# A change to a kernel

A Trainium2 kernel in raw Bass. Each change is traced through the code before it is run; then its result is given, and at the end why.

## The inputs

The reference program's inputs, by name, type and shape:

~~~text
x: float32 [8, 512, 256]
ctx_1024: float32 [8, 1024, 256]
mask_BxSxS2_bk0: bool [8, 512, 1024]
L0_xattn_w_q: float32 [256, 256]
L0_xattn_w_k: float32 [256, 256]
L0_xattn_w_v: float32 [256, 256]
L0_xattn_w_o: float32 [256, 256]
L0_ffn_w_router: float32 [256]
L0_ffn_W_qkv: float32 [768, 256]
L0_ffn_W_out: float32 [256, 256]
L0_ffn_g1: float32 [256]
L0_ffn_g2: float32 [256]
L0_ffn_W1: float32 [682, 256]
L0_ffn_W2: float32 [682, 256]
L0_ffn_W3: float32 [256, 682]
~~~

## The kernel

This version passes the check below. Parts that the changes do not touch are left out, as marked.

~~~python
from contextlib import ExitStack
import concourse.bass as bass
from concourse import mybir
P = 128
B = 8
S = 512
SK = 1024
D = 256
H = 16
HD = D // H
KC = D // P
QT = S // P
KT = SK // P
M2 = 2
H8 = H // M2
G = 4
HG = H // G
NPAIR = 6
K_PART = [0, 0, 0, 1, 1, 2]
Q_PART = [0, 1, 2, 0, 1, 0]
K_RUNS = [(0, 0, 3, 1), (1, 3, 2, 1), (2, 5, 1, 1)]
Q_RUNS = [(0, 0, 2, 3), (0, 5, 1, 1), (1, 1, 2, 3), (2, 2, 1, 1)]
N_RUNS = len(K_RUNS) + len(Q_RUNS)
ROW_MASK = NPAIR * HD
ROW_MAX = ROW_MASK + 1
ROWS = ROW_MAX + 3
CAP = 128
DFF = 682
FT = 6
BIG = 2.0 ** 30
SAFE = 60.0
LN_EPS = 1e-5
RMS_EPS = 1e-6
# ... lines 34 to 37 left out
ALU = mybir.AluOpType
ACT = mybir.ActivationFunctionType
AX = mybir.AxisListType
def take(eng, sem, n=1):
    eng.wait_ge(sem, n)
    eng.sem_inc(sem, -n)
def program(nc, io, out):
    dram = lambda name, shape, dt: nc.dram_tensor(name, shape, dt, kind="Internal").ap()
# ... lines 46 to 49 left out
    with ExitStack() as top:
        sb = lambda name, shape, dt=F32: top.enter_context(nc.sbuf_tensor(name, shape, dt))
        bank = [top.enter_context(nc.psum_tensor(f"bank{i}", [P, 512], F32)) for i in range(4, 8)]
        pair_bank = [top.enter_context(nc.psum_tensor(f"pair_bank{i}", [P, 2, 512], F32)) for i in range(2)]
# ... lines 54 to 61 left out
def project_phase(nc, top, io, ks_dram, qs_dram, v_dram, banks, ident, flags, flags_i, ones3):
    with ExitStack() as ctx:
        sb = lambda name, shape, dt=F32: ctx.enter_context(nc.sbuf_tensor(name, shape, dt))
        sem = lambda name: top.enter_context(nc.semaphore(name))
# ... lines 66 to 116 left out
        USE = {"k00": 0, "k01": 1, "k10": 2, "k11": 3, "v0": 4, "v1": 5, "v2": 6, "v3": 7,
# ... lines 118 to 120 left out
        tile_free = lambda kind, m, half: bank_free[USE[f"q{m}" if kind == "q" else f"k{m}{half}"]]
        def part(i, kind, m, half, j):
            return parts_q[i][m][:, j, :] if kind == "q" else parts_k[i][m][:, j, half * 512:(half + 1) * 512]
        block = ctx.enter_context(nc.Block())
        @block.sync
        def _(sp):
            def weights(w, src, s):
                sp.dma_start(w[:], src.rearrange("(c p) n -> p c n", p=P)).then_inc(s, 16)
            def load(b, i):
                take(sp, ctx_free)
                sp.dma_start(ctx_sb[i][:], io["ctxT"][b].rearrange("(c p) k -> p c k", p=P)).then_inc(ctx_in[i], 16)
                take(sp, x_free)
                sp.dma_start(x_sb[i][:], io["x"][b].rearrange("(t p) d -> p t d", p=P)).then_inc(x_in[i], 16)
                take(sp, mask_free)
                sp.dma_start(mask_u8[i][:], io["mask"][b].rearrange("(t p) k -> p t k", p=P)).then_inc(mask_in[i], 16)
            def store_parts(b, i, m, parts, dst, runs):
                blocks = dst[b, m, 0:ROW_MASK].rearrange("(r d) h k -> (d h) r k", d=HD)
                for j, r0, n, step in runs:
                    src = parts[:, j, :].unsqueeze(1)
                    sp.dma_start(blocks[:, r0:r0 + (n - 1) * step + 1:step, :],
                                 src.broadcast_to([P, n, src.shape[2]])).then_inc(parts_stored[i], 16)
# ... lines 142 to 172 left out
        def _(pool):
# ... lines 174 to 178 left out
            pool.drain()
            nc.gpsimd.affine_select(out=ident[:], in_=ident[:], compare_op=ALU.not_equal, fill=1.0, base=0,
                                    pattern=[[-1, P]], channel_multiplier=1)
            for d in range(HD):
                last = nc.gpsimd.affine_select(out=block_of[:], in_=block_of[:], compare_op=ALU.not_equal, fill=1.0,
                                               base=-H8 * d, pattern=[[-1, H8]], channel_multiplier=1)
                pool.drain()
            pool.drain().then_inc(const_ready, 1)
            nc.gpsimd.memset(zeros_bf[:], 0.0).then_inc(zeros_ready, 1)
            nc.gpsimd.memset(ones3[:], 1.0)
            with pool.Fori(0, B // 2) as bb:
                for i in range(2):
# ... lines 191 to 194 left out
                    for n, (kind, m, half) in enumerate(qk_tiles):
                        take(pool, mid_ready)
                        nc.gpsimd.tensor_tensor(part(i, kind, m, half, 2), rest[n % 3][:], part(i, kind, m, half, 1),
                                                ALU.subtract).then_inc(rest_used, 1)
                        pool.drain().then_inc(k_parts_ready if kind == "k" else q_parts_ready, 1)
        @block.scalar
        def _(act):
            with act.Fori(0, B // 2) as bb:
                for i in range(2):
                    def head_part(n):
                        kind, m, half = qk_tiles[n]
                        take(act, qk_ready)
                        nc.scalar.activation(part(i, kind, m, half, 0), tile_bank(kind, m, half), ACT.Copy
                                             ).then_inc(head_part_ready, 1)
                    def middle_part(n):
                        kind, m, half = qk_tiles[n]
                        take(act, rest_ready)
                        nc.scalar.activation(part(i, kind, m, half, 1), rest[n % 3][:], ACT.Copy).then_inc(mid_ready, 1)
                    def mask_sum(t):
                        nc.scalar.activation(mask_bf[:, t], mask_u8[i][:, t], ACT.Copy, accum_out=masked[:, t:t + 1])
# ... lines 215 to 247 left out
        def _(dve):
# ... lines 249 to 259 left out
            with dve.Fori(0, B // 2) as bb:
                for i in range(2):
# ... lines 262 to 269 left out
                    def rest_and_max(n):
                        kind, m, half = qk_tiles[n]
                        take(dve, head_part_ready)
                        take(dve, rest_used)
                        nc.vector.tensor_tensor(rest[n % 3][:], tile_bank(kind, m, half), part(i, kind, m, half, 0),
                                                ALU.subtract).then_inc(rest_ready, 1)
                        nc.vector.tensor_reduce(absmax[:, n:n + 1], tile_bank(kind, m, half), op=ALU.max, axis=AX.X,
                                                apply_absolute_value=True).then_inc(tile_free(kind, m, half), 1)
                    for n in range(4):
                        rest_and_max(n)
# ... lines 280 to 328 left out
        def _(pe):
            pe.wait_ge(wk_in, 16)
            def use_bank(name):
                take(pe, bank_free[USE[name]])
                return banks[USE[name]]
            with pe.Fori(0, B // 2) as bb:
                for i in range(2):
                    def project(kind, m, half):
                        w, src = (wq, xnT) if kind == "q" else (wk, ctx_sb[i])
                        dst = use_bank(f"q{m}" if kind == "q" else f"k{m}{half}")
                        for kc in range(KC):
                            last = nc.tensor.matmul(dst, w[:, kc, m * P:(m + 1) * P],
                                                    src[:, kc, half * 512:(half + 1) * 512],
                                                    start=(kc == 0), stop=(kc == KC - 1))
                        last.then_inc(qk_ready, 1)
# ... lines 344 to 380 left out
            nc.tensor.matmul(banks[7][0:B * M2, 0:H8], ab[:].rearrange("p b m -> p (b m)"), block_of[:],
                             start=True, stop=True).then_inc(bound_ready, 1)
            take(pe, bound_sb)
            nc.tensor.transpose(banks[7][0:1, 0:B * M2], bound[:], ident[0:B * M2, 0:B * M2]).then_inc(bound_t_ready, 1)
def maximum_phase(nc, top, io, ks_dram, qs_dram, mask_dram, pair_bank, bank, ident, flags_i):
    with ExitStack() as ctx:
        sb = lambda name, shape, dt=F32: ctx.enter_context(nc.sbuf_tensor(name, shape, dt))
        sem = lambda name: top.enter_context(nc.semaphore(name))
# ... lines 389 to 397 left out
        rest = sb("max_rest", [H8, S])
        parts = sb("max_parts", [H8, 3, S], BF16)
        mask_in, mask_done, mask_stored = sem("mmask_in"), sem("mmask_done"), sem("mmask_stored")
        mask_ready, mask_used = sem("mmask_ready"), sem("mmask_used")
# ... lines 402 to 408 left out
        def _(sp):
            general = sp.value_load(flags_i[0:1, 0:1], min_val=0, max_val=1)
            with sp.If(general == 1):
                with sp.Fori(0, B) as b:
# ... lines 413 to 415 left out
                    for m in range(M2):
                        sp.dma_start(ks[0:ROW_MAX], ks_dram[b, m, 0:ROW_MAX]).then_inc(qk_in, 16)
                        sp.dma_start(qs[0:ROW_MAX], qs_dram[b, m, 0:ROW_MAX]).then_inc(qk_in, 16)
                        take(sp, parts_ready)
                        sp.dma_start(qs_dram[b, m, ROW_MAX:ROWS].rearrange("r h k -> h r k"), parts[:]
                                     ).then_inc(parts_stored, 16)
                        take(sp, parts_stored, 16)
                    take(sp, mask_stored, 16)
        @block.vector
        def _(dve):
            general = dve.value_load(flags_i[0:1, 0:1], min_val=0, max_val=1)
            with dve.If(general == 1):
# ... lines 428 to 430 left out
                with dve.Fori(0, B) as b:
# ... lines 432 to 442 left out
                    for m in range(M2):
                        for h in range(H8):
                            for t in range(QT):
                                i = t % 2
                                take(dve, s_ready[i])
                                nc.vector.tensor_reduce(neg_max[:, t, h:h + 1], pair_bank[i][:], op=ALU.max, axis=AX.XY,
                                                        negate=True).then_inc(s_read[i], 1)
                        dve.drain().then_inc(neg_ready, 1)
                        take(dve, negT_ready)
                        neg_t = bank[0][0:H8, :]
                        nc.vector.tensor_copy(parts[:, 0], neg_t)
                        dve.drain()
                        nc.vector.tensor_tensor(rest[:], neg_t, parts[:, 0], ALU.subtract)
                        dve.drain()
                        nc.vector.tensor_copy(parts[:, 1], rest[:])
                        dve.drain()
                        nc.vector.tensor_tensor(parts[:, 2], rest[:], parts[:, 1], ALU.subtract)
                        dve.drain().then_inc(parts_ready, 1)
        @block.tensor
        def _(pe):
            general = pe.value_load(flags_i[0:1, 0:1], min_val=0, max_val=1)
            with pe.If(general == 1):
                take(pe, lower_ready)
                with pe.Fori(0, B) as b:
                    take(pe, mask_ready)
                    for m in range(M2):
                        take(pe, qk_in, 32)
                        for h in range(H8):
                            for t in range(QT):
                                i = t % 2
                                take(pe, s_read[i])
                                for e in range(2):
                                    cols = slice(e * 512, (e + 1) * 512)
                                    nc.tensor.matmul(pair_bank[i][:, e], qs[0:ROW_MAX, h, t * P:(t + 1) * P],
                                                     ks[0:ROW_MAX, h, cols], start=True, stop=False)
                                    last = nc.tensor.matmul(pair_bank[i][:, e], lower[:], mask_fix[:, t, cols],
                                                            start=False, stop=True)
                                last.then_inc(s_ready[i], 1)
                        take(pe, neg_ready)
# ... lines 482 to 484 left out
def main_phase(nc, top, io, out, ks_dram, qs_dram, v_dram, mask_dram, pair_bank, bank, ident, flags_i, ones3):
    o_bank, misc = bank[0:2], bank[2:4]
    with ExitStack() as ctx:
        sb = lambda name, shape, dt=F32: ctx.enter_context(nc.sbuf_tensor(name, shape, dt))
        sem = lambda name: top.enter_context(nc.semaphore(name))
# ... lines 490 to 502 left out
        wout = sb("wout", [P, G, D])
        w1, w2 = (sb(n, [P, KC, FT * P]) for n in ("w1", "w2"))
        w3 = sb("w3", [P, FT, D])
        wr_b, g1_b, g2_b = (sb(n, [P, D]) for n in ("wr_b", "g1_b", "g2_b"))
        iota_r = sb("iota_r", [P, CAP])
        before = sb("before", [P, QT, S], BF16)
        block_of = sb("block_of2", [P, H8])
        causal = sb("causal", [P, CAP])
        neg_half = sb("neg_half2", [P, QT])
        x1 = sb("x1", [P, QT, D])
        y = sb("y", [P, QT, D])
        base = sb("base", [P, QT, D])
        out_sb = sb("out_sb", [P, QT, D])
        stats = sb("stats2", [P, QT, 6])
# ... lines 517 to 522 left out
        prod = den_rows[:, 0:D]
        rank = sb("rank", [P, QT])
        sel = sb("sel", [P, QT, CAP])
        sel_t = sb("sel_t", [P, S])
        x_sel = sb("x_sel", [P, D])
        x_keep = sb("x_keep", [P, D])
        ms = sb("ms", [P, 4])
        hid = sb("hid", [P, D])
        hid_t = sb("hid_t", [P, KC, CAP])
        q_t = sb("q_t", [P, KC, CAP])
        v_s = sb("v_s", [P, H, 32])
        k_block = sb("k_block", [P, M2, H8, CAP])
        p_t = k_block[:].rearrange("p m h k -> p (m h) k")
        sc = sb("sc", [P, H, CAP])
        s_max = sb("s_max", [P, H])
# ... lines 538 to 567 left out
        N_W = 1 + 1 + 4 + 1 + 1 + 2 + 3
        @block.sync
        def _(sp):
            general = sp.value_load(flags_i[0:1, 0:1], min_val=0, max_val=1)
            def load_group(b, g):
                m, h0 = g // (G // M2), (g % (G // M2)) * HG
                take(sp, group_free)
                sp.dma_start(ks[0:ROW_MAX, g], ks_dram[b, m, 0:ROW_MAX, h0:h0 + HG, :]).then_inc(group_in[g], 16)
                sp.dma_start(qs[0:ROWS, g], qs_dram[b, m, :, h0:h0 + HG, :]).then_inc(group_in[g], 16)
                if g == G - 1:
                    with sp.If(general == 1):
                        take(sp, maskfix_free)
                        sp.dma_start(mask_fix[:], mask_dram[b].rearrange("(t p) k -> p t k", p=P)).then_inc(maskfix_in, 16)
                take(sp, v_in_free)
                src = v_dram[b].rearrange("(t p) n -> p t n", p=P)[:, :, g * HG * HD:(g + 1) * HG * HD]
                sp.dma_start(v_in_sb[g % 2][:], src).then_inc(v_in[g % 2], 16)
            def compact(g):
                if g == 0:
                    take(sp, ot_free)
                take(sp, opad_ready)
                r0 = (g % 2) * HG * HD
                for j in range(HG):
                    sp.dma_start(o_t[r0 + HD * j:r0 + HD * (j + 1), g // 2], o_pad[32 * j:32 * j + HD, g]
                                 ).then_inc(ot_ready, 16)
            def load_x(b):
                take(sp, xres_free)
                sp.dma_start(x1[:], io["x"][b].rearrange("(t p) d -> p t d", p=P)).then_inc(xres_in, 16)
            def store(b):
                take(sp, out_ready)
                sp.dma_start(out[b].rearrange("(t p) d -> p t d", p=P), out_sb[:]).then_inc(out_stored, 16)
# ... lines 598 to 605 left out
            for j in range(HG):
                sp.dma_start(wout[32 * j:32 * j + HD], wout_rows[j]).then_inc(w_in, 16)
            sp.dma_start(w1[:, :, 0:DFF], io["w1T"].rearrange("(c p) n -> p c n", p=P)).then_inc(w_in, 16)
            sp.dma_start(w2[:, :, 0:DFF], io["w2T"].rearrange("(c p) n -> p c n", p=P)).then_inc(w_in, 16)
            full = DFF // P
# ... lines 611 to 640 left out
        def _(pool):
            def spread_v(g):
                take(pool, v_in[g % 2], 16)
                take(pool, va_free)
                nc.gpsimd.tensor_copy(va[:, :, g, :, 0:HD], v_in_sb[g % 2][:].rearrange("p t (h d) -> p t h d", h=HG)
                                      ).then_inc(va_ready, 1)
                pool.drain().then_inc(v_in_free, 1)
            nc.gpsimd.memset(va[:].rearrange("p t g h c -> p (t g h) c")[:, :, HD:32], 1.0)
            nc.gpsimd.memset(v_s[:, :, HD:32], 1.0)
            nc.gpsimd.memset(wout[:], 0.0)
            nc.gpsimd.memset(w1[:, :, DFF:], 0.0)
            nc.gpsimd.memset(w2[:, :, DFF:], 0.0)
            nc.gpsimd.memset(w3[:, DFF // P], 0.0)
# ... lines 654 to 659 left out
            nc.gpsimd.memset(causal[:], 0.0)
            nc.gpsimd.iota(iota_r[:], pattern=[[1, CAP]], base=0, channel_multiplier=0,
                           allow_small_or_imprecise_dtypes=True)
            pool.drain()
            for t in range(QT):
                nc.gpsimd.affine_select(out=before[:, t], in_=before[:, t], compare_op=ALU.is_gt, fill=0.0,
                                        base=t * P, pattern=[[-1, S]], channel_multiplier=1)
            nc.gpsimd.affine_select(out=block_of[:], in_=block_of[:], compare_op=ALU.is_ge, fill=0.0,
                                    base=0, pattern=[[-HD, H8]], channel_multiplier=1)
            nc.gpsimd.affine_select(out=causal[:], in_=causal[:], compare_op=ALU.is_ge, fill=-1e30,
                                    base=0, pattern=[[-1, CAP]], channel_multiplier=1)
            pool.drain()
            nc.gpsimd.affine_select(out=block_of[:], in_=block_of[:], compare_op=ALU.is_gt, fill=0.0,
                                    base=HD, pattern=[[HD, H8]], channel_multiplier=-1)
            pool.drain().then_inc(consts, 1)
            def rms(col):
                take(pool, ms_ready)
                nc.gpsimd.tensor_scalar(ms[:, col + 1:col + 2], ms[:, col:col + 1], 1.0 / D, RMS_EPS, ALU.mult, ALU.add)
                pool.drain()
                nc.gpsimd.tensor_tensor(ms[:, col:col + 1], ms[:, col + 1:col + 2], neg_half[:, 0:1], ALU.pow
                                        ).then_inc(rms_ready, 1)
            def norm():
                take(pool, var2_ready)
                nc.gpsimd.tensor_scalar(veps[:], mv[:, :, 1], LN_EPS, None, ALU.add)
                pool.drain()
                nc.gpsimd.tensor_tensor(rstd[:], veps[:], neg_half[:], ALU.pow).then_inc(rstd2_ready, 1)
            def make_base():
                take(pool, y_ready)
                take(pool, base_free)
                nc.gpsimd.tensor_tensor(base[:], x1[:], y[:], ALU.add).then_inc(base_ready, 1)
                pool.drain().then_inc(xres_free, 1)
            def batch(first, last):
                norm()
                spread_v(3)
                rms(0)
                if not first:
                    rms(2)
                if not last:
                    spread_v(0)
                    spread_v(1)
                make_base()
                if not last:
                    spread_v(2)
            for g in (2, 3, 0, 1, 2):
                spread_v(g)
            batch(first=True, last=False)
            with pool.Fori(2, B - 1) as b:
                batch(first=False, last=False)
            batch(first=False, last=True)
            norm()
            rms(0)
            rms(2)
            make_base()
            rms(2)
        def act_step(act, s):
            for pr in range(2):
                take(act, s_ready[pr])
                nc.scalar.activation(probs[s % 2][:, 2 * pr:2 * pr + 2, :], pair_bank[pr][:], ACT.Exp,
                                     scale=HD ** -0.5).then_inc(s_read[pr], 1)
        def act_ffn(act, stage):
            if stage == "selT":
                take(act, selT_ready)
                nc.scalar.activation(sel_t[:], misc[1][:], ACT.Copy).then_inc(misc_free[1], 1)
                act.drain().then_inc(selT_sb, 1)
            elif stage == "spread":
                take(act, spread_ready)
                nc.scalar.activation(all_scores[:], misc[1][:], ACT.Copy).then_inc(misc_free[1], 1)
                act.drain().then_inc(all_ready, 1)
            elif stage == "hid2T":
                take(act, hid2T_ready)
                nc.scalar.activation(hid_t[:], misc[1][:, 0:KC * CAP].rearrange("p (c k) -> p c k", c=KC), ACT.Copy
                                     ).then_inc(misc_free[1], 1)
                act.drain().then_inc(hid2T_sb, 1)
            elif stage == "hidT":
                take(act, hidT_ready)
                nc.scalar.activation(hid_t[:], misc[1][:, 0:KC * CAP].rearrange("p (c k) -> p c k", c=KC), ACT.Copy
                                     ).then_inc(misc_free[1], 1)
                act.drain().then_inc(hidT_sb, 1)
            elif stage == "qv":
                take(act, qv_ready)
                nc.scalar.activation(q_t[:], misc[1][:, 0:KC * CAP].rearrange("p (c k) -> p c k", c=KC), ACT.Copy)
                nc.scalar.activation(v_s[:, :, 0:HD], misc[1][:, D:2 * D].rearrange("p (h d) -> p h d", h=H), ACT.Copy).then_inc(misc_free[1], 1)
                act.drain().then_inc(qv_sb, 1)
            elif stage == "exp":
                take(act, scm_ready)
                nc.scalar.activation(sc[:], sc[:], ACT.Exp, scale=HD ** -0.5).then_inc(p_ready, 1)
            elif stage.startswith("pT"):
                n = int(stage[2])
                take(act, pT_ready)
                nc.scalar.activation(p_t[:, 4 * n:4 * n + 4, :], misc[n % 2][:].rearrange("p (h k) -> p h k", h=4), ACT.Copy
                                     ).then_inc(misc_free[n % 2], 1)
                if n == 3:
                    act.drain().then_inc(pT_sb, 1)
            elif stage in ("u0", "u1"):
                r = int(stage[1])
                take(act, u_ready)
                take(act, sig_used)
                nc.scalar.activation(sig[r][:], misc[0][:, 0:3 * P], ACT.Exp, scale=-1.0)
                nc.scalar.activation(up[r][:], misc[0][:, 0:3 * P], ACT.Copy).then_inc(misc_free[0], 1)
            elif stage in ("w0", "w1"):
                r = int(stage[1])
                take(act, w_ready)
                nc.scalar.activation(gate[:, 3 * r:3 * r + 3], misc[1][:, 0:3 * P].rearrange("p (f k) -> p f k", f=3),
                                     ACT.Copy).then_inc(misc_free[1], 1)
                act.drain().then_inc(sig_ready, 1)
        @block.scalar
        def _(act):
            def batch(parts):
                for s in range(G * KT):
                    act_step(act, s)
                    for part, stage, at in ACT_SLOT:
                        if at == s and part in parts:
                            act_ffn(act, stage)
            batch("")
            batch("A")
            with act.Fori(2, B) as b:
                batch("AB")
            for part, stage, at in ACT_SLOT:
                act_ffn(act, stage)
            for part, stage, at in ACT_SLOT:
                if part == "B":
                    act_ffn(act, stage)
        def normalised(dve, dst, src, free):
            nc.vector.tensor_copy(o_sb[:], src[:]).then_inc(free, 1)
            dve.drain()
            nc.vector.transpose(den[:], o_sb[:])
            dve.drain()
            nc.vector.reciprocal(inv[:], den[:].rearrange("p (c r) -> p c r", r=32)[:, :, HD])
            dve.drain()
            nc.vector.tensor_copy(den[:].rearrange("p (c r) -> p c r", r=32), inv[:].unsqueeze(2).broadcast_to([P, S // 32, 32]))
            dve.drain()
            nc.vector.transpose(den_rows[:], den[:])
            dve.drain()
            return nc.vector.tensor_tensor(dst, o_sb[:], den_rows[:], ALU.mult)
        def group_end(dve, g):
            dve.drain()
            take(dve, o_ready)
            dve.sem_inc(group_free, 1)
            dve.sem_inc(va_free, 1)
            normalised(dve, o_pad[:, g], o_bank[g % 2], o_free).then_inc(opad_ready, 1)
        def square_sum(dve, src, col):
            nc.vector.scalar_tensor_tensor(out=prod, in0=src, scalar=1.0, in1=src, op0=ALU.mult, op1=ALU.mult,
                                           accum_out=ms[:, col:col + 1])
            dve.drain().then_inc(ms_ready, 1)
        def dve_ffn(dve, stage):
            dve.drain()
            if stage == "x1":
                take(dve, xres_in, 16)
                for pr in range(2):
                    take(dve, wo_ready)
                    nc.vector.tensor_tensor(x1[:, 2 * pr:2 * pr + 2], x1[:, 2 * pr:2 * pr + 2],
                                            misc[pr][:].rearrange("p (t d) -> p t d", t=2), ALU.add
                                            ).then_inc(misc_free[pr], 1)
                    dve.drain()
                    for t in (2 * pr, 2 * pr + 1):
                        nc.vector.bn_stats(stats[:, t], x1[:, t])
                dve.sem_inc(ot_free, 1)
                dve.drain()
                for t in range(QT):
                    nc.vector.bn_aggr(mv[:, t], stats[:, t])
                dve.drain().then_inc(var2_ready, 1)
            elif stage == "y":
                take(dve, rstd2_ready)
                for t in range(QT):
                    nc.vector.tensor_scalar(y[:, t], x1[:, t], mv[:, t, 0:1], rstd[:, t:t + 1], ALU.subtract, ALU.mult)
                dve.drain().then_inc(y_ready, 1)
                for t in range(QT):
                    unused = (den, den_rows)[t // 2][:, (t % 2) * D:(t % 2 + 1) * D]
                    nc.vector.scalar_tensor_tensor(out=unused, in0=y[:, t], scalar=1.0, in1=wr_b[:], op0=ALU.mult,
                                                   op1=ALU.mult, accum_out=score[:, t:t + 1])
                dve.drain().then_inc(score_ready, 1)
            elif stage == "rank":
                take(dve, all_ready)
                for t in range(QT + 2):
# ... lines 834 to 836 left out
                    if 1 <= t <= QT:
                        nc.vector.scalar_tensor_tensor(out=ties[(t - 1) % 2][:], in0=all_scores[:],
                                                       scalar=score[:, t - 1:t], in1=ties[(t - 1) % 2][:],
                                                       op0=ALU.is_gt, op1=ALU.add, accum_out=rank[:, t - 1:t])
                    if t >= 2:
                        nc.vector.tensor_scalar(sel[:, t - 2], iota_r[:], rank[:, t - 2:t - 1], None, ALU.is_equal)
                    if t < QT + 1:
                        dve.drain()
                dve.drain().then_inc(sel_ready, 1)
            elif stage == "hid":
                take(dve, gather_ready)
                nc.vector.tensor_copy(x_sel[:], misc[1][:, 0:D]).then_inc(misc_free[1], 1)
                dve.drain()
                square_sum(dve, x_sel[:], 0)
                take(dve, rms_ready)
                nc.vector.scalar_tensor_tensor(out=hid[:], in0=x_sel[:], scalar=ms[:, 0:1], in1=g1_b[:],
                                               op0=ALU.mult, op1=ALU.mult).then_inc(hid_ready, 1)
            elif stage == "k_block":
                take(dve, k_ready)
                for m in range(M2):
                    src = misc[0][:, m * CAP:(m + 1) * CAP]
                    last = nc.vector.tensor_tensor(k_block[:, m], src.unsqueeze(1).broadcast_to([P, H8, CAP]),
                                                   block_of[:].unsqueeze(2).broadcast_to([P, H8, CAP]), ALU.mult)
                last.then_inc(misc_free[0], 1)
                dve.drain().then_inc(kb_ready, 1)
            elif stage == "softmax":
                for n in range(4):
                    take(dve, sc_ready)
# ... lines 865 to 870 left out
                nc.vector.tensor_tensor(sc[:], sc[:], s_max[:].unsqueeze(2).broadcast_to([P, H, CAP]), ALU.subtract
                                        ).then_inc(scm_ready, 1)
            elif stage == "keep":
                nc.vector.tensor_copy(x_keep[:], x_sel[:])
            elif stage == "os":
                take(dve, pv_ready)
                normalised(dve, os_t[:].rearrange("p g k -> p (g k)"), misc[0], misc_free[0]).then_inc(os_ready, 1)
            elif stage == "hid2":
                take(dve, att_ready)
                nc.vector.tensor_copy(att[:], misc[0][:, 0:D]).then_inc(misc_free[0], 1)
# ... lines 881 to 883 left out
                square_sum(dve, x_keep[:], 2)
                take(dve, rms_ready)
                nc.vector.scalar_tensor_tensor(out=x_keep[:], in0=x_keep[:], scalar=ms[:, 2:3], in1=g2_b[:],
                                               op0=ALU.mult, op1=ALU.mult).then_inc(hid2_ready, 1)
            elif stage in ("gate0", "gate1"):
                r = int(stage[4])
                take(dve, sig_ready)
                nc.vector.tensor_scalar(sig[r][:], sig[r][:], 1.0, None, ALU.add)
                half = gate[:, 3 * r:3 * r + 3]
                nc.vector.tensor_tensor(half, half, up[r][:].rearrange("p (f k) -> p f k", f=3), ALU.mult)
                dve.drain()
                nc.vector.reciprocal(sig[r][:], sig[r][:])
                dve.drain()
                nc.vector.tensor_tensor(half, half, sig[r][:].rearrange("p (f k) -> p f k", f=3), ALU.mult
                                        ).then_inc(gate_ready, 1)
                dve.drain().then_inc(sig_used, 1)
            elif stage == "delta":
                take(dve, ff_ready)
                nc.vector.tensor_tensor(att[:], att[:], misc[0][:, 0:D], ALU.add).then_inc(misc_free[0], 1)
                dve.drain().then_inc(delta_ready, 1)
            elif stage == "base":
                take(dve, base_ready)
            elif stage == "out":
                take(dve, out_stored, 16)
                for pr in (1, 0):
                    take(dve, scat_ready)
                    nc.vector.tensor_tensor(out_sb[:, 2 * pr:2 * pr + 2], base[:, 2 * pr:2 * pr + 2],
                                            misc[pr][:].rearrange("p (t d) -> p t d", t=2), ALU.add
                                            ).then_inc(misc_free[pr], 1)
                dve.drain().then_inc(out_ready, 1)
                dve.sem_inc(base_free, 1)
        @block.vector
        def _(dve):
            nc.vector.tensor_scalar(lower[:], ident[:], -BIG, None, ALU.mult)
            dve.sem_inc(maskfix_free, 1)
            dve.sem_inc(group_free, G)
            dve.sem_inc(va_free, G)
            dve.sem_inc(v_in_free, 2)
            dve.sem_inc(o_free, 2)
            dve.sem_inc(ot_free, 1)
            dve.sem_inc(misc_free[0], 1)
            dve.sem_inc(misc_free[1], 1)
            dve.sem_inc(xres_free, 1)
            dve.sem_inc(sig_used, 2)
            dve.sem_inc(base_free, 1)
            dve.sem_inc(out_stored, 16)
            dve.drain().then_inc(lower_set, 1)
            def batch(parts, attention=True):
                for part, stage in DVE_ORDER:
                    if part == "group":
                        if attention:
                            group_end(dve, stage)
                    elif part in parts:
                        dve_ffn(dve, stage)
            batch("")
            take(dve, consts)
            batch("A")
            with dve.Fori(2, B) as b:
                batch("AB")
            batch("AB", attention=False)
            batch("B", attention=False)
        def scores(pe, s, general, first):
            g, t = s // KT, s % KT
            if t == 0:
                take(pe, group_in[g], 32)
            if general and s == 0:
                if not first:
                    take(pe, s_read[0])
                    take(pe, s_read[1])
                    pe.sem_inc(maskfix_free, 1)
                take(pe, maskfix_in, 16)
            for pr in range(2):
                if s > 0 or (not first and not general):
                    take(pe, s_read[pr])
                for e in range(2):
                    j = 2 * pr + e
                    last = nc.tensor.matmul(pair_bank[pr][:, e], ks[0:ROWS, g, j, t * P:(t + 1) * P],
                                            qs[0:ROWS, g, j, :], start=True, stop=not general)
                    if general:
                        for n in range(QT):
                            last = nc.tensor.matmul(pair_bank[pr][:, e, n * P:(n + 1) * P],
                                                    mask_fix[:, n, t * P:(t + 1) * P], lower[:],
                                                    start=False, stop=(n == QT - 1))
                last.then_inc(s_ready[pr], 1)
        def values(pe, s):
            g, t = s // KT, s % KT
            if t == 0:
                take(pe, va_ready)
                take(pe, o_free)
            for j in range(HG):
                last = nc.tensor.matmul(o_bank[g % 2][32 * j:32 * j + 32], va[:, t, g, j], probs[s % 2][:, j],
                                        start=(t == 0), stop=(t == KT - 1))
            if t == KT - 1:
                last.then_inc(o_ready, 1)
        def pe_attention(pe, parts, general, first=False):
            for s in range(G * KT):
                scores(pe, s, general, first)
                if s > 0 or not first:
                    values(pe, (s - 1) % (G * KT))
                for part, stage, at in PE_SLOT:
                    if at == s and part in parts:
                        pe_ffn(pe, stage)
        def transposes(dst, srcs):
            for n, src in enumerate(srcs):
                last = nc.tensor.transpose(dst[:, n * P:(n + 1) * P], src, ident[:])
            return last
        def product(dst, pairs):
            for n, (a, c) in enumerate(pairs):
                last = nc.tensor.matmul(dst, a, c, start=(n == 0), stop=(n == len(pairs) - 1))
            return last
        def pe_ffn(pe, stage):
            if stage in ("wo0", "wo1", "wo2", "wo3"):
                t = int(stage[2])
                pr, e = t // 2, t % 2
# ... lines 998 to 1002 left out
                if e == 1:
                    last.then_inc(wo_ready, 1)
            elif stage == "spread":
                take(pe, score_ready)
                take(pe, misc_free[1])
                transposes(misc[1], [score[:, t:t + 1].broadcast_to([P, P]) for t in range(QT)]).then_inc(spread_ready, 1)
            elif stage == "gather":
                take(pe, sel_ready)
                take(pe, misc_free[1])
                product(misc[1][:, 0:D], [(sel[:, t], y[:, t]) for t in range(QT)]).then_inc(gather_ready, 1)
            elif stage == "selT":
                take(pe, misc_free[1])
                transposes(misc[1], [sel[:, t] for t in range(QT)]).then_inc(selT_ready, 1)
            elif stage == "hid2T":
                take(pe, hid2_ready)
                take(pe, misc_free[1])
                transposes(misc[1], [x_keep[:, c * P:(c + 1) * P] for c in range(KC)]).then_inc(hid2T_ready, 1)
            elif stage == "hidT":
                take(pe, hid_ready)
                take(pe, misc_free[1])
                transposes(misc[1], [hid[:, c * P:(c + 1) * P] for c in range(KC)]).then_inc(hidT_ready, 1)
            elif stage == "qv":
                take(pe, hidT_sb)
                take(pe, misc_free[1])
# ... lines 1027 to 1029 left out
                product(misc[1][:, D:2 * D], [(hid_t[:, c], wqkv[:, c, 2 * D:3 * D]) for c in range(KC)]
                        ).then_inc(qv_ready, 1)
            elif stage in ("k0", "k1"):
                n = int(stage[1])
                if n == 0:
# ... lines 1035 to 1037 left out
                if n == 1:
                    last.then_inc(k_ready, 1)
            elif stage in ("sc0", "sc1"):
                m = int(stage[2])
                if m == 0:
                    take(pe, kb_ready)
                    take(pe, qv_sb)
                for e in range(2):
                    take(pe, misc_free[e])
                    nc.tensor.matmul(misc[e][:], q_t[:, m], k_block[:, m, 4 * e:4 * e + 4, :], start=True, stop=True
                                     ).then_inc(sc_ready, 1)
            elif stage in ("pT0", "pT1"):
                m = int(stage[2])
                if m == 0:
                    take(pe, p_ready)
                for e in range(2):
                    take(pe, misc_free[e])
                    h0 = 8 * m + 4 * e
                    transposes(misc[e], [sc[:, h] for h in range(h0, h0 + 4)]).then_inc(pT_ready, 1)
            elif stage in ("pv0", "pv1"):
                r = int(stage[2])
                if r == 0:
                    take(pe, pT_sb)
                    take(pe, misc_free[0])
                for g in range(2 * r, 2 * r + 2):
                    for j in range(HG):
                        last = nc.tensor.matmul(misc[0][32 * j:32 * j + 32, g * CAP:(g + 1) * CAP], v_s[:, HG * g + j],
                                                p_t[:, HG * g + j], start=True, stop=True)
                if r == 1:
                    last.then_inc(pv_ready, 1)
            elif stage.startswith("wout"):
# ... lines 1069 to 1073 left out
                if g == G - 1:
                    last.then_inc(att_ready, 1)
            elif stage in ("u0", "u1", "w0", "w1a", "w1b"):
                r = int(stage[1])
                if stage == "u0":
                    take(pe, hid2T_sb)
                w, i, ready = (w1, 0, u_ready) if stage[0] == "u" else (w2, 1, w_ready)
                tiles = {"w1a": (0, 1), "w1b": (2,)}.get(stage, (0, 1, 2))
                if 0 in tiles:
                    take(pe, misc_free[i])
                for f in tiles:
                    last = product(misc[i][:, f * P:(f + 1) * P],
                                   [(w[:, c, (3 * r + f) * P:(3 * r + f + 1) * P], hid_t[:, c]) for c in range(KC)])
                if 2 in tiles:
                    last.then_inc(ready, 1)
            elif stage in ("down0", "down1"):
                r = int(stage[4])
                take(pe, gate_ready)
                if r == 0:
                    take(pe, misc_free[0])
                for f in range(3 * r, 3 * r + 3):
                    last = nc.tensor.matmul(misc[0][:, 0:D], gate[:, f], w3[:, f], start=(f == 0), stop=(f == FT - 1))
                if r == 1:
                    last.then_inc(ff_ready, 1)
            elif stage in ("scat1", "scat0"):
                pr = int(stage[4])
                if pr == 1:
                    take(pe, delta_ready)
                    take(pe, selT_sb)
                take(pe, misc_free[pr])
                for e in range(2):
                    t = 2 * pr + e
                    last = nc.tensor.matmul(misc[pr][:, e * D:(e + 1) * D], sel_t[:, t * P:(t + 1) * P], att[:],
                                            start=True, stop=True)
                last.then_inc(scat_ready, 1)
        @block.tensor
        def _(pe):
            in_general = pe.value_load(flags_i[0:1, 0:1], min_val=0, max_val=1)
            pe.wait_ge(rows_set, 16)
            take(pe, lower_set)
            def batches(general):
                pe_attention(pe, "", general, first=True)
                pe.wait_ge(w_in, 16 * N_W)
                pe_attention(pe, "A", general)
                with pe.Fori(2, B) as b:
                    pe_attention(pe, "AB", general)
                take(pe, s_read[0])
                take(pe, s_read[1])
                values(pe, G * KT - 1)
            with pe.If(in_general == 1):
                batches(True)
            with pe.Else():
                batches(False)
            for part, stage, at in PE_SLOT:
                pe_ffn(pe, stage)
            for part, stage, at in PE_SLOT:
                if part == "B":
                    pe_ffn(pe, stage)
PE_SLOT = [("B", "pv0", 1), ("B", "pv1", 1), ("B", "selT", 2), ("A", "wo0", 3), ("A", "wo1", 4), ("A", "wo2", 5),
           ("A", "wo3", 6), ("B", "wout0", 7), ("B", "wout1", 8), ("A", "spread", 9), ("B", "wout2", 10),
           ("B", "wout3", 11), ("A", "gather", 13), ("A", "hidT", 15), ("A", "qv", 16), ("A", "k0", 17), ("A", "k1", 18),
           ("B", "hid2T", 18), ("B", "u0", 19), ("B", "w0", 20), ("B", "u1", 21), ("B", "w1a", 22), ("B", "w1b", 23),
           ("A", "sc0", 24), ("A", "sc1", 25), ("B", "down0", 26), ("B", "down1", 27),
           ("B", "scat1", 28), ("B", "scat0", 29), ("A", "pT0", 30), ("A", "pT1", 31)]
ACT_SLOT = [("B", "selT", 2), ("A", "spread", 9), ("A", "hidT", 15), ("A", "qv", 17),
            ("B", "hid2T", 18), ("B", "u0", 19), ("B", "w0", 20), ("B", "u1", 21), ("B", "w1", 23), ("A", "exp", 28),
            ("A", "pT0", 30), ("A", "pT1", 30), ("A", "pT2", 31), ("A", "pT3", 31)]
DVE_ORDER = [("B", "base"), ("B", "os"), ("A", "x1"), ("A", "y"), ("A", "rank"), ("A", "hid"), ("group", 0),
             ("B", "hid2"), ("A", "k_block"), ("group", 1), ("B", "gate0"), ("B", "gate1"), ("A", "softmax"),
             ("B", "delta"), ("group", 2), ("B", "out"), ("A", "keep"), ("group", 3)]
def kernel(**inputs):
    import numpy as np
    import concourse.bacc as bacc
    from concourse import mybir
    from concourse.bass_utils import run_bass_kernel_spmd
    c = np.ascontiguousarray
    a = {k: np.asarray(v) for k, v in inputs.items()}
    def head_minor(w):
        return c(w.reshape(M2, H8, HD, D).transpose(0, 2, 1, 3).reshape(D, D).T)
    arrays = {
        "x": c(a["x"]),
        "ctxT": c(a["ctx_1024"].transpose(0, 2, 1)),
        "mask": c(a["mask_BxSxS2_bk0"]),
        "wqT": head_minor(a["L0_xattn_w_q"]),
        "wkT": head_minor(a["L0_xattn_w_k"]),
        "wvT": c(a["L0_xattn_w_v"].T),
        "woT": c(a["L0_xattn_w_o"].T),
        "w_router": c(a["L0_ffn_w_router"]),
        "wqkvT": c(a["L0_ffn_W_qkv"].T),
        "woutT": c(a["L0_ffn_W_out"].T),
        "g1": c(a["L0_ffn_g1"]),
        "g2": c(a["L0_ffn_g2"]),
        "w1T": c(a["L0_ffn_W1"].T),
        "w2T": c(a["L0_ffn_W2"].T),
        "w3T": c(a["L0_ffn_W3"].T),
    }
    nc = bacc.Bacc("TRN2", target_bir_lowering=False, num_devices=1)
    io = {n: nc.dram_tensor(f"in_{n}", v.shape, mybir.dt.from_np(v.dtype), kind="ExternalInput").ap()
          for n, v in arrays.items()}
    out = nc.dram_tensor("out_dram", (B, S, D), mybir.dt.float32, kind="ExternalOutput").ap()
    program(nc, io, out)
    r = run_bass_kernel_spmd(nc, [{f"in_{n}": v for n, v in arrays.items()}], core_ids=[0])
    return r.results[0]["out_dram"]
~~~

## The check

Each version is built for the chip and then run in the instruction-level simulator with its race detector on. The run must end, and the outputs must be finite and agree with the reference within bounds. A version can fail by a data race, a semaphore race, a deadlock, NaN or inf, wrong values, a read of memory that it has not written, or a refusal by the build. The simulator fills memory that was never written with NaN and refuses most reads of bytes that still belong to an earlier tile.

## Change 1, to the kernel above

~~~diff
--- before.py
+++ after.py
@@ -1129,13 +1129,13 @@
             for part, stage, at in PE_SLOT:
                 if part == "B":
                     pe_ffn(pe, stage)
-PE_SLOT = [("B", "pv0", 1), ("B", "pv1", 1), ("B", "selT", 2), ("A", "wo0", 3), ("A", "wo1", 4), ("A", "wo2", 5),
-           ("A", "wo3", 6), ("B", "wout0", 7), ("B", "wout1", 8), ("A", "spread", 9), ("B", "wout2", 10),
+PE_SLOT = [("B", "pv0", 1), ("B", "pv1", 1), ("A", "wo0", 2), ("A", "wo1", 3), ("A", "wo2", 4),
+           ("A", "wo3", 5), ("B", "selT", 6), ("B", "wout0", 6), ("B", "wout1", 7), ("A", "spread", 8), ("B", "wout2", 10),
            ("B", "wout3", 11), ("A", "gather", 13), ("A", "hidT", 15), ("A", "qv", 16), ("A", "k0", 17), ("A", "k1", 18),
            ("B", "hid2T", 18), ("B", "u0", 19), ("B", "w0", 20), ("B", "u1", 21), ("B", "w1a", 22), ("B", "w1b", 23),
            ("A", "sc0", 24), ("A", "sc1", 25), ("B", "down0", 26), ("B", "down1", 27),
            ("B", "scat1", 28), ("B", "scat0", 29), ("A", "pT0", 30), ("A", "pT1", 31)]
-ACT_SLOT = [("B", "selT", 2), ("A", "spread", 9), ("A", "hidT", 15), ("A", "qv", 17),
+ACT_SLOT = [("A", "spread", 8), ("A", "hidT", 15), ("A", "qv", 17),
             ("B", "hid2T", 18), ("B", "u0", 19), ("B", "w0", 20), ("B", "u1", 21), ("B", "w1", 23), ("A", "exp", 28),
             ("A", "pT0", 30), ("A", "pT1", 30), ("A", "pT2", 31), ("A", "pT3", 31)]
 DVE_ORDER = [("B", "base"), ("B", "os"), ("A", "x1"), ("A", "y"), ("A", "rank"), ("A", "hid"), ("group", 0),
~~~

### Trace

1. The diff, hunk by hunk.
 - `PE_SLOT`, first rows: `("B","selT")` goes from slot 2 to slot 6, after `wo3`. `wo0` to `wo3` go from 3–6 to 2–5, `wout0`/`wout1` from 7/8 to 6/7, and `spread` from 9 to 8. Touched: PSUM `misc[0]`/`misc[1]`, `misc_free`, `selT_ready`, `wo_ready`, `spread_ready`.
 - `ACT_SLOT`, first row: `("B","selT",2)` is removed and `spread` goes from 9 to 8. Touched: `sel_t`, `misc[1]`, `misc_free[1]`, `selT_sb`, `selT_ready`, `all_scores`.
 - `DVE_ORDER` is context only.

2. The removed entry reaches one branch: `if stage == "selT": take(act, selT_ready)`, then `nc.scalar.activation(sel_t[:], misc[1][:], ACT.Copy).then_inc(misc_free[1], 1)`, then `act.drain().then_inc(selT_sb, 1)`. Every `act_ffn` call iterates over `ACT_SLOT`, in `batch` and in both tail loops. No remaining row carries "selT", so the branch is never traced. Four things leave with it: the wait on `selT_ready`, the write of `sel_t`, one increment of `misc_free[1]` per use, and the only printed increment of `selT_sb`. Does another engine take over the work? `DVE_ORDER` has no selT stage, and no printed Pool or SP line writes `sel_t`. The hidden lines of `dve_ffn` sit inside the `rank`, `softmax` and `hid2` stages; where each stands matters in step 5.

3. The first full attention batches, with `misc_free[1]` starting at 1 from `dve.sem_inc(misc_free[0], 1)` and its sibling line. `batch("")` runs no stages. In batch "A", wo2/wo3 fill `misc[1]`; the head of that stage is left out (998 to 1002), while its release is printed: `.then_inc(misc_free[pr], 1)` in DVE "x1". Then spread takes and ACT releases, gather takes and DVE "hid" releases, and hidT and qv do the same through ACT. Softmax's releases are left out, but the passing chain continues through `pT3`, which returns the token. selT is a "B" stage and does not run here. Does the earlier `wo0` at slot 2 block this batch? The last group's `values` is issued at s = 0, so `o_ready`, DVE group 3 and SP `compact` can all proceed. That order closes.

4. spread at slot 8 in batch "A": PE issues `scores(8)` and `values(7)` first, so ACT's `act_step(act, 8)` has both `s_ready` tokens before it waits on `spread_ready`. `score_ready` comes from DVE "y", ahead of `("group", 0)`. The move to 8 makes no cycle by itself.

5. First "AB" trip, b = 2.
 - PE at s = 1: pv0 and pv1 use `misc[0]`. At s = 2–5: wo0 to wo3; DVE "os" releases `misc[0]`, and DVE "x1" releases `misc[0]` and `misc[1]`. `misc_free[1]` is then 1.
 - PE at s = 6: selT executes `take(pe, misc_free[1])`, value 0, and its transposes increment `selT_ready`. Nothing waits on it.
 - PE at s = 6 and 7: wout0 and wout1 (body partly left out, 1069 to 1073) accumulate the product that DVE "hid2" reads from `misc[0]`.
 - PE at s = 8: spread executes `take(pe, score_ready)` and then `take(pe, misc_free[1])`. Who can raise it from 0? ACT has done steps 0–8 and then sits in spread at `take(act, spread_ready)`, which only this PE stage increments. DVE finishes "x1" and "y" and enters "rank" at `take(dve, all_ready)`, which ACT's spread raises. Later releasers, "hid", "softmax" and "out", lie behind that wait on DVE, and their unseen lines cannot run before it; 834 to 836 also lie behind it. Pool never increments `misc_free`.
 - So PE waits for ACT or DVE, ACT waits for PE, and DVE waits for ACT. The cycle is closed from printed lines.

6. If a token did appear, would the kernel then complete? `scat1` at slot 28 does `take(pe, selT_sb)`, whose increment is gone, so PE would stop there too. A read of unwritten `sel_t` by scat lies behind that wait and is not reached.

7. Could another fault precede the stop? selT's PE write to `misc[1]` follows x1's release of that bank, so it does not collide with the DVE read. `sel` for selT was written by the preceding batch's "rank", and the next "rank" lies behind spread, so it is intact at slot 6. Both the `general` and the `Else` arm run the same slots, so the flag does not matter.

8. Weighing: the stop at spread, s = 8 of the first "AB" batch, is certain on every schedule and comes before the `selT_sb` starvation. The run is forecast to deadlock with PE on `misc_free[1]`, ACT on `spread_ready` and DVE on `all_ready`.

Verdict before the run: it deadlocks (chance of passing: 2 in 100).

### Result

The version deadlocked.

~~~text
DeadlockException: Deadlock detected!
simulate(): machine quiescent with 5 timeline(s) still parked — deadlock:
  Core 0: ACT waits for PE, PE waits for ACT.
  The program has branches, so an instruction said to be still to come may never run.
  Core 0: ACT is stuck at I-2955 (EventSemaphore, just before kernel.py:726): spread_ready (Sem201) is 0 and must be >= 1. PE I-8065 (Matmult, kernel.py:988) would add 1, but comes 4 instructions after I-8061, where PE is stuck; 1 more instruction would add to it.
  Core 0: PE is stuck at I-8061 (EventSemaphore, just before kernel.py:988): misc_free1 (Sem193) is 0 and must be >= 1. ACT I-2956 (Activation, kernel.py:726) would add 1, but comes 1 instruction after I-2955, where ACT is stuck; 29 more instructions would add to it.
  Core 0: DVE is stuck at I-3520 (EventSemaphore, just before kernel.py:835): all_ready (Sem205) is 0 and must be >= 1. ACT I-2957 (Drain, just before kernel.py:717) would add 1, but comes 2 instructions after I-2955, where ACT is stuck; 1 more instruction would add to it.
  Core 0: PL is stuck at I-2392 (EventSemaphore, just before kernel.py:677): ms_ready (Sem209) is 0 and must be >= 1. DVE I-3545 (Drain, just before kernel.py:852) would add 1, but comes 24 instructions after I-3520, where DVE is stuck; 4 more instructions would add to it.
  Core 0: SP is stuck at I-2098 (EventSemaphore, just before kernel.py:590): opad_ready (Sem221) is 0 and must be >= 1. DVE I-3564 (TensorTensor, kernel.py:793) would add 1, but comes 41 instructions after I-3520, where DVE is stuck; 3 more instructions would add to it.
~~~

## Trying a fix

Steps 2 and 5 found this: without the ACT row for `selT`, `misc_free1` is 0 at PE I-8061, so `spread_ready` (ACT I-2955) and `all_ready` (DVE I-3520) stay 0. The repair restores that row at PE's slot 6, ahead of `spread`; this also restores `sel_t` and `selT_sb`.

~~~diff
--- before.py
+++ after.py
@@ -1136,5 +1136,5 @@
            ("A", "sc0", 24), ("A", "sc1", 25), ("B", "down0", 26), ("B", "down1", 27),
            ("B", "scat1", 28), ("B", "scat0", 29), ("A", "pT0", 30), ("A", "pT1", 31)]
-ACT_SLOT = [("A", "spread", 8), ("A", "hidT", 15), ("A", "qv", 17),
+ACT_SLOT = [("B", "selT", 6), ("A", "spread", 8), ("A", "hidT", 15), ("A", "qv", 17),
             ("B", "hid2T", 18), ("B", "u0", 19), ("B", "w0", 20), ("B", "u1", 21), ("B", "w1", 23), ("A", "exp", 28),
             ("A", "pT0", 30), ("A", "pT1", 30), ("A", "pT2", 31), ("A", "pT3", 31)]
~~~

ACT consumes `selT_ready` after step 6, copies `misc[1]`, and returns the token that `spread` takes at slot 8; `selT_sb` then feeds `scat1`. Row order also matches PE in both tail loops. `sel` is rewritten only after `spread`, and the previous scatters precede the new `selT` on PE. The remaining risk is the left-out heads of `wo` and `wout` in their earlier slots; none of those moves crosses a group boundary wait, so a pass is likely. Chance of passing: 93 in 100.

The patched version passed the check.

The run confirms that restoring the `selT` row cures the deadlock with all the new PE slots kept; nothing is given up, and the patched version was not run on a chip. The forecast's "none of those moves crosses a group boundary wait" is false: `wout1` now precedes the take of `group_in[1]` in `scores(8)`, and `spread` the takes in `values(8)`. Both meet fewer waits. The left-out `wo` and `wout` heads stay unread.

## Why change 1 failed

The rule is from the code: each take of `misc_free[1]` needs a consumer that gives the token back before the next take can pass. Before the change, `("B", "selT", 2)` stood in both `PE_SLOT` and `ACT_SLOT`, so ACT emptied the bank that PE filled. Moving PE's slots back alone would not restore that.

The same waits would hang a chip: the engines meet only through semaphores, and the Trainium skill's page on debugging hangs lists unsatisfiable waits as a cause of hangs.

The trace in hindsight. Step 2 decided it, by listing what leaves with the ACT row; step 5 followed the missing token to the circle that the message prints. Its values hold: 1 after x1, 0 after selT, stop at slot 8.

Steps 3 and 5 touched left-out lines (the head of the wo stages, softmax, the wout body). The count of 1 after x1 rests on the unprinted takes of the wo stages and releases of softmax, so "closed from printed lines" in step 5 holds for the waits and not for the count. The first result bears the count out and settles that no unseen line supplies the token.

Step 6 names a second fault, the lost increment of `selT_sb` before `take(pe, selT_sb)` in scat1. It was not reached in the failing run. The patched version does not have it, since the restored row brings that increment back too.

To carry over. When a change edits per-engine stage tables, check that each stage that takes a bank token on one engine still has the row on the engine that empties the bank and returns it, and list every wait and increment in a deleted row's branch.
